# A change to a kernel

A Trainium2 kernel in raw Bass. Each change is traced through the code before it is run; then its result is given, and at the end why.

## The inputs

From the reference program:

~~~python
kernel_name = 'mk_adaln_ffn_d2_seqx_r4_2459a0'
~~~

The reference program's inputs, by name, type and shape:

~~~text
x: float32 [2, 1024, 256]
itok_Sx32_0_1023: int32 [1024, 32]
condB_uprev: float32 [2]
itok_B_0_15: int32 [2]
mask_SxS_bk0: bool [1024, 1024]
mask_Sx32_bk1: bool [1024, 32]
L0_cond_Wq: float32 [256, 256]
L0_cond_bq: float32 [256]
L0_cond_Wk: float32 [256, 256]
L0_cond_bk: float32 [256]
L0_cond_Wv: float32 [256, 256]
L0_cond_bv: float32 [256]
L0_cond_Wo: float32 [256, 256]
L0_cond_bo: float32 [256]
L0_ffn_w1: float32 [256, 1024]
L0_ffn_b1: float32 [1024]
L0_ffn_w2: float32 [1024, 256]
L0_ffn_b2: float32 [256]
L1_cond_fc1_w: float32 [1024, 256]
L1_cond_fc1_b: float32 [1024]
L1_cond_fc2_w: float32 [192, 1024]
L1_cond_fc2_b: float32 [192]
L1_cond_experts_w: float32 [16, 64, 1024]
L1_cond_experts_b: float32 [16, 64]
L1_ffn_router_w: float32 [8, 256]
L1_ffn_expert_weights: float32 [8, 256, 256]
~~~

## The kernel

This version passes the check below. Parts that the changes do not touch are left out, as marked.

~~~python
import concourse.bass as bass
from concourse import mybir
from contextlib import ExitStack
import numpy as np
F32 = mybir.dt.float32
F32R = mybir.dt.float32r
F16 = mybir.dt.float16
BF16 = mybir.dt.bfloat16
I32 = mybir.dt.int32
U8 = mybir.dt.uint8
U32 = mybir.dt.uint32
ALU = mybir.AluOpType
ACT = mybir.ActivationFunctionType
AX = mybir.AxisListType
P = 128
B, S, D, H = 2, 1024, 256, 16
DH = D // H
K_SPARSE = 32
N = B * S
KD = D // P
# ... lines 21 to 24 left out
NE = 8
HG = 4
# ... lines 27 to 36 left out
QC = 512
CHUNKS = N // QC
TT_ = QC // P
UNITS = B * GROUPS
JOBS = 8
# ... lines 42 to 48 stand in the diff
AHEAD_AT = (1, 1, 4, 6)
EARLY_HI, EARLY_LO = (4, 5, 19, 27, 35), (12, 12, 21)
LAG = 12
C_ID, C_HM, C_E8, C_KEY, C_SUM, C_END = 0, 128, 136, 144, 152, 184
NT, NQ = FEW_KEYS // P, S // P
# ... lines 54 to 76 left out
def bass_adaln_ffn(nc, io, out, room, made):
    ctx = ExitStack()
    with ctx:
        def sb(name, shape, dt, at=ctx):
            return at.enter_context(nc.sbuf_tensor(name, shape, dt))
        def sem(name):
            return ctx.enter_context(nc.semaphore(name))
# ... lines 84 to 86 left out
        attT = sb("attT", [P, KD, N], F32)
# ... lines 88 to 110 left out
        L = {k: sem("ld_" + k) for k in ("cst", "ramp", "x0", "x1", "wqkv", "bqkv", "idx", "entries", "u", "small", "cols", "mask")}
        s = {k: sem(k) for k in ("consts_ready", "idx_ready", "lam_exp", "self_setup", "greatest", "greatest_full",
# ... lines 113 to 130 left out
        def way_sem(name):
            if name not in way_sems:
                way_sems[name] = sem("way_" + name)
            return way_sems[name]
        def setup_dve(dve):
            dve.wait_ge(L["idx"], 32)
            nc.vector.scalar_tensor_tensor(idxm[:, :], idx4[:, :], 1.0, msk4[:, :].bitcast(U8),
                                           ALU.add, ALU.mult).then_inc(s["idx_ready"], 1)
            dve.wait_ge(s["idx_ready"], 1)
            nc.vector.tensor_reduce(flags[:, 0:1], idxm[:, :], AX.X, ALU.max).then_inc(s["greatest"], 1)
            dve.wait_ge(s["lam_exp"], 1)
            nc.vector.tensor_scalar(lam[:, 1, :], lam[:, 1, :], LAMBDA_MAX, None, ALU.mult).then_inc(s["self_setup"], 1)
# ... lines 143 to 145 left out
            nc.vector.tensor_scalar(lam[:, 4, :], lam[:, 1, :], 1.0, -1.0, ALU.min, ALU.mult).then_inc(s["self_setup"], 1)
# ... lines 147 to 172 left out
        class Few:
# ... lines 174 to 270 left out
            def misc_order(self):
                order = []
# ... lines 273 to 286 left out
            def prepare(self):
                order = self.misc_order()
# ... lines 289 to 314 left out
            def tensor(self, pe):
                order = self.order
# ... lines 317 to 487 left out
            def act(self, act):
# ... lines 489 to 491 left out
                for what, i in [*self.opening(), *self.due()]:
# ... lines 493 to 541 left out
                    if what == "guard_keys":
# ... lines 543 to 545 left out
                        for h in range(HG):
                            mm = nc.scalar.activation(self.KG[:, i % 2, h, :], self.KT[:, :], ACT.Copy,
                                                      scale=headmask[:, HG * (i % 2) + h:HG * (i % 2) + h + 1])
# ... lines 549 to 580 left out
                    if what == "turn":
                        b, half = divmod(i, GROUPS // 2)
                        for k in range(2):
                            n = 2 * i + k
                            act.wait_ge(self.s["at_full"], n + 1)
                            t0 = b * S + k * 512
# ... lines 587 to 663 left out
        class Attention:
# ... lines 665 to 717 left out
            def compare_act(self, act, m, k):
                def op(eq, one):
# ... lines 720 to 723 left out
                    nc.scalar.activation(apart, iota16[:, 0:self.sh.T], ACT.Abs, bias=one,
                                         scale=-1.0).then_inc(self.s["self_act"], 1)
# ... lines 726 to 983 left out
            def act(self, act):
# ... lines 985 to 990 left out
                for c in range(sh.NC):
# ... lines 992 to 1004 left out
                    for what, i in self.due(c):
# ... lines 1006 to 1051 left out
                        if what == "score":
                            n = u0 * JOBS + i
                            if i % (GROUPS * JOBS) == 0:
# ... lines 1055 to 1060 left out
                                nc.scalar.activation(W[:, :], self.maskT[:, :].bitcast(U8), ACT.Exp, bias=lam[:, 4, b:b + 1],
                                                     scale=lam[:, 3, b:b + 1]).then_inc(self.s["bias_exp"], 1)
# ... lines 1063 to 1080 left out
                        if what == "turn":
                            hg = u0 // 2 + i
                            b, half = divmod(i, GROUPS // 2)
                            for q4 in range(0, sh.NQ, sh.QP):
                                k = hg * (sh.NQ // sh.QP) + q4 // sh.QP
                                act.wait_ge(self.s["at_full"], k + 1)
                                t0 = b * S + c * sh.SQ + q4 * P
# ... lines 1088 to 1107 left out
            def vector(self, dve):
# ... lines 1109 to 1138 left out
                for c in range(sh.NC):
                    u0 = c * UNITS
                    for what, m, k in self.counting(c):
# ... lines 1142 to 1150 left out
                        if what == "counts":
# ... lines 1152 to 1158 left out
                            nc.vector.tensor_scalar(Mneg[:, i * sh.T:(i + 1) * sh.T], cnt, 0.0, -BIG, ALU.is_equal,
                                                    ALU.mult).then_inc(self.s["cnt_out"], 1)
                    for what, i in self.due(c):
# ... lines 1162 to 1178 left out
                        if what == "weigh":
                            n = u0 * JOBS + i
                            r = (n % JOBS) // HG
                            if i % (GROUPS * JOBS) == 0:
# ... lines 1183 to 1185 left out
                                nc.vector.tensor_scalar(W[:, :], W[:, :], lam[:, 5, b:b + 1], None,
                                                        ALU.mult).then_inc(self.s["self_dve"], 1)
                                self.nd += 1
                                dve.wait_ge(self.s["self_dve"], self.nd)
                                nc.vector.scalar_tensor_tensor(W[:, :], self.CT[:, :], lam[:, 2, b:b + 1], W[:, :],
                                                               ALU.mult, ALU.add).then_inc(self.s["w_ready"], 1)
# ... lines 1192 to 1194 left out
                            nc.vector.scalar_tensor_tensor(pr, pr, FMAX, W[:, r * 1024:r * 1024 + 1024], ALU.min,
                                                           ALU.mult).then_inc(self.s["s_prob"], 1)
                        if what == "norm":
# ... lines 1198 to 1200 left out
                            for q4 in range(0, sh.NQ, sh.QP):
# ... lines 1202 to 1208 left out
                                nc.vector.tensor_tensor(o.rearrange("p q (h d) -> p q h d", d=DH), ps[:, :, :, 0:DH],
                                                        rd[:, :, :, None].to_broadcast([P, sh.QP, HG, DH]),
                                                        ALU.mult).then_inc(self.s["on_out"], 1)
# ... lines 1212 to 1230 left out
        class Split:
            def __init__(self, name, shape, at=ctx):
                self.hi = sb(name + "_hi", [P] + shape, F32R, at)
                self.lo = sb(name + "_lo", [P] + shape, F32R, at)
# ... lines 1235 to 1253 left out
        pw = sb("pw", [P, 4], F32)
        y = sb("y", [P, 2, D], F32)
        chosen = y[:, 0, 0:SORTED * 2 * TT_ * NE].rearrange("p (c k t e) -> p c k t e", k=2, t=TT_, e=NE)
        earlier_expert = y[:, 0, 192:256].rearrange("p (e f) -> p e f", f=NE)
        earlier_row = y[:, 1, 0:64].bitcast(BF16)
# ... lines 1259 to 1270 stand in the diff
        with ExitStack() as first_layers:
            Wo = Split("Wo", [KD, D], first_layers)
# ... lines 1273 to 1289 stand in the diff
        at_ = iter(range(0, QC, 32))
        def table(n):
            a = next(at_)
            for _ in range((n - 1) // 32):
# ... lines 1294 to 1300 stand in the diff
        def flat(w, n0, n):
            out = []
            for part in (w.hi, w.lo):
                a = part[:]
                if len(a.shape) == 3:
                    a = a.rearrange("p a b -> p (a b)")
                elif len(a.shape) == 4:
# ... lines 1308 to 1324 left out
        LD = {k: sem(k) for k in ("ld_stage0", "ld_stage1", "w_hi", "w_lo0", "w_lo1", "ld_rw", "ld_residual")}
# ... lines 1326 to 1330 left out
        def load_pieces(sp, which, eid):
            for i in which:
# ... lines 1333 to 1336 left out
                if loads[0] == "fc2b":
                    st = st.rearrange("p (k o) -> p k o", o=P)
                    sp.dma_start(st[:, :, 0:P - PART], io["fc2b"]).then_inc(LD[f"ld_stage{i % 2}"], 16)
                    sp.dma_start(st[:, :, P - PART:P], io["experts"][:, bass.ds(eid[loads[1]], 1), :, :].rearrange(
                        "p a k o -> p (a k) o")).then_inc(LD[f"ld_stage{i % 2}"], 16)
                else:
                    sp.dma_start(st[:, 0:loads[2]], io[loads[0]][:, loads[1]:loads[1] + loads[2]]).then_inc(
                        LD[f"ld_stage{i % 2}"], 16)
        def split_hi(act, which):
            for i in which:
                act.wait_ge(LD[f"ld_stage{i % 2}"], load_values[i])
                hi = pieces[i][1][0]
                nc.scalar.copy(hi, staged[:, i % 2, 0:hi.shape[1]]).then_inc(LD["w_hi"], 1)
        def split_lo(engine, eng, which):
            for i in which:
                eng.wait_ge(LD["w_hi"], i + 1)
                hi, lo = pieces[i][1]
                engine.tensor_tensor(lo, staged[:, i % 2, 0:hi.shape[1]], hi.bitcast(F32),
                                     ALU.subtract).then_inc(LD[f"w_lo{i % 2}"], 1)
        EARLY, LATE = range(len(early)), range(len(early), len(pieces))
# ... lines 1357 to 1367 stand in the diff
        bo, b1, b2, f1b = cols[:, 0:2], cols[:, 2:10], cols[:, 10:12], cols[:, 12:20]
        def dense_jobs():
            n = {"act": 0, "dve": 0}
            def jobs_of(stage, c, which, eng):
                for i in which:
                    yield stage, c, i, eng, n[eng]
                    n[eng] += 1
            yield from jobs_of("ao", 0, range(KD), "act")
            for c in range(CHUNKS + 1):
                if c < CHUNKS:
                    yield from jobs_of("h", c, range(1), "act")
                    if c:
                        yield from jobs_of("rows", c - 1, range(TT // 2), "act")
                    yield from jobs_of("h", c, range(1, KW // 2), "act")
# ... lines 1382 to 1388 stand in the diff
                    if c:
                        yield from jobs_of("rank", c - 1, range(1), "dve")
                    yield from jobs_of("y", c, range(1, KD), "dve")
                    if c == SORTED:
                        yield "blocks", c, 0, "", 0
# ... lines 1394 to 1411 stand in the diff
            if stage in ("ao", "h", "y", "gelu", "c"):
                split_no[stage, c, i] = len(split_no) + 1
        number = {(stage, c, i): n for stage, c, i, e, n in jobs}
        def read_last(c):
            return number["router", c, 0] if c < SORTED else number["experts", c, TT * 5 - 1]
# ... lines 1417 to 1424 left out
        def dense_tensor(pe, part):
            def bank(e, n):
                if n >= 4:
                    pe.wait_ge(d["a_out" if e == "act" else "v_out"], n - 3)
                return (ABANK if e == "act" else VBANK)[n % 4]
            whole = set()
            def weights(name):
                if name not in whole:
                    whole.add(name)
                    for st in range(2):
# ... lines 1435 to 1441 stand in the diff
                if stage == "rows":
                    pe.wait_ge(d["a_out"], number["c", c, KD - 1] + 1)
                    for j in range(2):
                        t = 2 * i + j
                        for k in range(KD):
                            mm = nc.tensor.transpose(ps[:, j * D + k * P:j * D + k * P + P],
                                                     V[:, number["c", c, k] % 3, t * P:t * P + P], ident)
                if stage == "rank":
                    pe.wait_ge(d["picked"], c + 1)
                    if c == 0:
                        pe.wait_ge(d["ld_order"], 48)
# ... lines 1453 to 1457 left out
                if stage == "turned":
                    pe.wait_ge(rows_sem[i % ROW_RING], 16 * (i // ROW_RING + 1))
                    for k in range(KD):
                        mm = nc.tensor.transpose(ps[:, k * P:k * P + P], block_rows[:, i % ROW_RING, k * P:k * P + P], ident)
                if stage == "sorted":
                    weights("ew")
                    if i % REGS == 0:
                        pe.wait_ge(d["blocks_known"], 1)
# ... lines 1466 to 1468 left out
                    pe.wait_ge(d["v_out"], number["turned", c, i] + 1)
# ... lines 1470 to 1520 left out
                mm.then_inc(d["a_full" if e == "act" else "v_full"], 1)
# ... lines 1522 to 1525 left out
        def attention_hi(act, c):
            if c >= 2:
                act.wait_ge(d["v_full"], read_last(c - 2) + 1)
            nc.scalar.copy(cT.hi[:, :, :], attT[:, :, c * QC:(c + 1) * QC]).then_inc(d["at_hi"], 1)
        def dense_act(act, part):
            for stage, c, i, e, n in part:
# ... lines 1532 to 1536 left out
                if stage == "rank":
                    act.wait_ge(d["shared"], c + 1)
                    act.wait_ge(d["a_out"], number["base", c, TT - 1] + 1)
                    for t in range(TT):
                        ins = nc.scalar.activation(kept(c, t), kept(c, t), ACT.Identity, bias=pw[:, t:t + 1])
                    ins.then_inc(d["pw_added"], 1)
# ... lines 1543 to 1545 left out
                if stage == "turned":
                    act.wait_ge(d["v_full"], n + 1)
                    if i >= SPLIT_RING:
                        act.wait_ge(d["a_full"], number["sorted", c, i - SPLIT_RING] + 1)
                    nc.scalar.copy(blockT.hi[:, i % SPLIT_RING, :, :].rearrange("p k t -> p (k t)"),
                                   VBANK[n % 4][:, 0:D]).then_inc(d["block_hi"], 1)
                if e != "act":
# ... lines 1553 to 1567 stand in the diff
                        act.wait_ge(d["at_lo"], c + 1)
                    nc.scalar.copy(kept(c, i), ps[:, 0:D]).then_inc(d["a_out"], 1)
                    continue
                if n >= 3:
                    act.wait_ge(d["parts"], split_of_act[n - 3])
                v = V[:, n % 3, :]
                if stage == "ao":
                    nc.scalar.activation(v, ps, ACT.Identity, bias=bo[:, i:i + 1]).then_inc(d["a_out"], 1)
                if stage == "h":
                    nc.scalar.activation(v, ps, ACT.Relu, bias=b1[:, i:i + 1]).then_inc(d["a_out"], 1)
                    split_hi(act, late_at(stage, c, i))
                if stage == "gelu":
                    nc.scalar.activation(v, ps, ACT.Gelu, bias=f1b[:, i:i + 1]).then_inc(d["a_out"], 1)
                    split_hi(act, late_at(stage, c, i))
                if stage == "c":
                    if c == 0 and i == 0:
                        act.wait_ge(L["small"], 16 * 6)
                    nc.scalar.activation(v, ps, ACT.Identity,
                                         bias=cbias[:, c * QC // S, i:i + 1]).then_inc(d["a_out"], 1)
                    split_hi(act, late_at(stage, c, i))
        split_of_act = []
        for stage, c, i, e, n in jobs:
            if e == "act":
                split_of_act.append(split_no.get((stage, c, i)) or split_of_act[-1])
        def attention_lo(pool, c):
            pool.wait_ge(d["at_hi"], c + 1)
            nc.gpsimd.tensor_tensor(cT.lo[:, :, :], attT[:, :, c * QC:(c + 1) * QC], cT.hi[:, :, :].bitcast(F32),
                                    ALU.subtract).then_inc(d["at_lo"], 1)
        def dense_pool(pool):
            pool.wait_ge(s["attention_done"], 1)
            attention_lo(pool, 1)
            for c in range(SORTED):
                if c + 2 < CHUNKS:
                    attention_lo(pool, c + 2)
                pool.wait_ge(d["a_out"], number["rows", c, TT // 2 - 1] + 1)
# ... lines 1603 to 1621 stand in the diff
                nd[0] += 1
                ins.then_inc(d["self_dense"], 1)
            def settle():
                dve.wait_ge(d["self_dense"], nd[0])
            def split(tile, v, at):
                link(nc.vector.tensor_copy(tile.hi[at], v))
                settle()
                nc.vector.tensor_tensor(tile.lo[at], v, tile.hi[at].bitcast(F32), ALU.subtract).then_inc(d["parts"], 1)
            def find_blocks():
                dve.wait_ge(d["at_lo"], SORTED + 1)
# ... lines 1632 to 1645 left out
                settle()
                link(nc.vector.tensor_tensor(past, blocks_to[:, None, :].to_broadcast([P, BLOCKS, NE]),
                                             block_no[:, :, None].to_broadcast([P, BLOCKS, NE]), ALU.is_le))
                settle()
                link(nc.vector.tensor_reduce(expert_of, past, AX.X, ALU.add))
                passed = scratch[:, 0:BLOCKS * NE].rearrange("p (s e) -> p s e", e=NE)
                link(nc.vector.tensor_tensor(passed, past, blocks_of[:, None, :].to_broadcast([P, BLOCKS, NE]), ALU.mult))
                settle()
                link(nc.vector.tensor_reduce(before_of, passed, AX.X, ALU.add))
                link(nc.vector.tensor_scalar(expert_at[:, 0:BLOCKS], expert_of, float(NE - 1), float(D), ALU.min, ALU.mult))
                link(nc.vector.tensor_scalar(first_row, expert_of, float(NE - 1), float(ROOM), ALU.min, ALU.mult))
                settle()
                link(nc.vector.tensor_tensor(left, block_no, before_of, ALU.subtract))
                settle()
                link(nc.vector.scalar_tensor_tensor(before_of, left, float(P), first_row, ALU.mult, ALU.add))
# ... lines 1661 to 1696 stand in the diff
                    link(nc.vector.tensor_copy(rw[:, :, 0, :], rw_in[:, :, :]))
                    settle()
                    nc.vector.tensor_tensor(rw[:, :, 1, :], rw_in[:, :, :], rw[:, :, 0, :].bitcast(F32),
                                            ALU.subtract).then_inc(d["rw_ready"], 1)
                if e == "act":
                    dve.wait_ge(d["a_out"], n + 1)
                    v = V[:, n % 3, :]
                    if stage == "ao":
                        if c and i == 0:
                            dve.wait_ge(d["a_full"], number["h", c - 1, KW - 1] + 1)
                        split(aoT, v, at)
                    if stage == "h":
                        if c and i == 0:
                            dve.wait_ge(d["a_full"], number["c", c - 1, KD - 1] + 1)
                        split(hT, v, at)
                    if stage == "gelu":
                        if i == 0:
                            dve.wait_ge(d["v_full"], number["y", c, KD - 1] + 1)
                        split(hT, v, at)
                    if stage == "c":
                        if i == 0:
                            dve.wait_ge(d["a_full"], number["ao", min(c + 1, CHUNKS - 1), KD - 1] + 1)
                            if c:
                                dve.wait_ge(d["v_full"], read_last(c - 1) + 1)
# ... lines 1721 to 1725 left out
                dve.wait_ge(d["v_full"], n + 1)
                if stage == "y":
                    if i == 0:
                        dve.wait_ge(LD["ld_residual"], 16 * (c + 1))
                        if c:
                            dve.wait_ge(d["a_full"], number["gelu", c - 1, KW - 1] + 1)
                            dve.wait_ge(d["a_full"], number["base", c - 1, TT - 1] + 1)
                    nc.vector.scalar_tensor_tensor(x1T[:, i, :], ps, b2[:, i:i + 1], x1T[:, i, :],
                                                   ALU.add, ALU.add).then_inc(d["v_out"], 1)
                    dve.wait_ge(d["v_out"], n + 1)
                    split(x1, x1T[:, i, :], at)
                if stage == "router":
# ... lines 1738 to 1742 left out
                    nc.vector.tensor_tensor(lg[:, :, :], both[:, :, 0, :], lg[:, :, :], ALU.add).then_inc(d["v_out"], 1)
# ... lines 1744 to 1749 left out
                    nc.vector.tensor_tensor(dl[:, :, :], lg[:, :, :], top[:, :, 0:1].to_broadcast([P, TT, NE]),
                                            ALU.subtract).then_inc(d["rt_sub"], 1)
# ... lines 1752 to 1758 left out
                    if c < SORTED:
                        settle()
                        if c:
                            dve.wait_ge(d["v_full"], number["rank", c - 1, 0] + 1)
                        nc.vector.tensor_tensor(either_expert, hot[:, 0, :, :].rearrange("p t e -> p (t e)"),
                                                hot[:, 1, :, :].rearrange("p t e -> p (t e)"),
                                                ALU.add).then_inc(d["picked"], 1)
# ... lines 1766 to 1793 left out
                    nc.vector.tensor_tensor(pw[:, :], rt[:, 10, :], rt[:, 11, :], ALU.add).then_inc(d["shared"], 1)
# ... lines 1795 to 1798 left out
                if stage == "turned":
                    dve.wait_ge(d["block_hi"], i + 1)
                    nc.vector.tensor_tensor(blockT.lo[:, i % SPLIT_RING, :, :].rearrange("p k t -> p (k t)"), ps[:, 0:D],
                                            blockT.hi[:, i % SPLIT_RING, :, :].rearrange("p k t -> p (k t)").bitcast(F32),
                                            ALU.subtract).then_inc(d["v_out"], 1)
                if stage == "rank":
# ... lines 1805 to 1811 left out
                    nc.vector.tensor_tensor(lg[:, :, :], held[:, first:first + TT, :],
                                            ps[:, 0:TT * NE].rearrange("p (t e) -> p t e", e=NE), ALU.add).then_inc(d["v_out"], 1)
# ... lines 1814 to 1816 left out
                    settle()
                    for k in range(2):
                        link(nc.vector.tensor_reduce(place[:, c, k, :], oh[:, k, :, :], AX.X, ALU.add))
                    settle()
                    nc.vector.tensor_copy(place_in[:, c, :, :], place[:, c, :, :]).then_inc(d["placed"], 1)
                if stage == "experts":
                    t, j = divmod(i, 5)
# ... lines 1824 to 1830 stand in the diff
                        ins.then_inc(d["v_out"], 1)
                        dve.wait_ge(d["v_out"], n + 1)
                    else:
                        e0 = 2 * (j - 1)
                        link(nc.vector.scalar_tensor_tensor(y[:, k % 2, :], ps[:, 0:D], gate[:, t, e0:e0 + 1],
                                                            y[:, k % 2, :], ALU.mult, ALU.add))
                        settle()
                        nc.vector.scalar_tensor_tensor(y[:, k % 2, :], ps[:, D:2 * D], gate[:, t, e0 + 1:e0 + 2],
                                                       y[:, k % 2, :], ALU.mult, ALU.add).then_inc(d["v_out"], 1)
                        dve.wait_ge(d["v_out"], n + 1)
        def clear_rows(sp):
            for i in range(NE):
                sp.dma_start(room[i * ROOM:(i + 1) * ROOM, :].rearrange("(p r) e -> p (r e)", p=P),
                             io["zeros"]).then_inc(d["cleared_rows"], 16)
        block = ctx.enter_context(nc.Block())
        @block.sync
        def _(sp):
            sp.dma_start(idx4[:, :], io["idx4"]).then_inc(L["idx"], 16)
            sp.dma_start(msk4[:, :], io["msk4"]).then_inc(L["idx"], 16)
            sp.dma_start(lam[:, 0, :], io["u"]).then_inc(L["u"], 16)
            sp.dma_start(cst[:, :], io["consts"]).then_inc(L["cst"], 16)
            sp.dma_start(wqkv, io["wqkv"]).then_inc(L["wqkv"], 16)
            sp.dma_start(bqkv, io["bqkv"]).then_inc(L["bqkv"], 16)
            for b in range(B):
                sp.dma_start(xT[:, :, b * S:(b + 1) * S], io["xT"][:, :, b * S:(b + 1) * S]).then_inc(L[f"x{b}"], 16)
            sp.dma_start(small[:, 0:2], io["expert_id"]).then_inc(L["small"], 16)
            sp.dma_start(cols[:, :], io["cols"]).then_inc(L["cols"], 16)
            sp.wait_ge(L["small"], 16)
            eid = [sp.value_load(small[0:1, b:b + 1], min_val=0, max_val=15) for b in range(B)]
            for b in range(B):
                sp.dma_start(cbias[:, b, 0:1], io["cshared"][:, 0:1], allow_slow_non_contiguous=True).then_inc(L["small"], 16)
                sp.dma_start(cbias[0:64, b, 1:2], io["cshared"][0:64, 1:2], allow_slow_non_contiguous=True).then_inc(L["small"], 16)
            for b in range(B):
                sp.dma_start(cbias[64:128, b, 1:2],
                             io["eb"][bass.ds(eid[b], 1), :].rearrange("a p -> p a"), allow_slow_non_contiguous=True).then_inc(L["small"], 16)
            def loads(att):
# ... lines 1867 to 1870 left out
                sp.dma_start(idx, io["idx"]).then_inc(L["entries"], 16)
                sp.dma_start(idm[:, :, :], io["idm"]).then_inc(L["entries"], 16)
                sp.dma_start(iota16[:, :], io["ramp"]).then_inc(L["ramp"], 16)
                for c in range(att.sh.NC):
                    if c:
                        sp.wait_ge(att.s["bias_exp"], B * c)
                    sp.dma_start(att.maskT[:, :].rearrange("p (t q) -> p t q", q=att.sh.SQ // 4),
                                 io["maskT"][:, :, c * att.sh.SQ // 4:(c + 1) * att.sh.SQ // 4]).then_inc(L["mask"], 16)
                sp.wait_ge(s["attention_done"], 1)
                load_pieces(sp, EARLY, eid)
                clear_rows(sp)
            either(sp, loads)
            load_pieces(sp, LATE[0:2], eid)
            sp.wait_ge(s["attention_done"], 1)
            sp.dma_start(rw_in[:, :, :], io["rw"]).then_inc(LD["ld_rw"], 16)
# ... lines 1886 to 1892 stand in the diff
                if i % REGS == 0:
                    now = regs[0:min(REGS, BLOCKS - i)]
                    sp.load(now, row_at[0:1, i:i + len(now)])
# ... lines 1896 to 1902 stand in the diff
            for stage, c, i, e, n in jobs:
                load_pieces(sp, [k + 2 for k in late_at(stage, c, i) if k + 2 < len(pieces)], eid)
                if stage == "turned":
                    if i == 0:
                        sp.wait_ge(d["blocks_known"], 1)
                        sp.wait_ge(d["scattered"], 16 * 2 * TT * SORTED)
                        sp.wait_ge(d["v_full"], number["y", SORTED, KD - 1] + 1)
                        for j in range(LOAD_AHEAD):
# ... lines 1911 to 1924 stand in the diff
                if stage == "experts" and i % 5 == 4:
                    sp.wait_ge(d["v_out"], n + 1)
                    t0 = (c * TT + i // 5) * P
                    sp.dma_start(out[t0:t0 + P, :], y[:, k % 2, :]).then_inc(d[f"stored{k % 2}"], 16)
# ... lines 1929 to 1935 stand in the diff
                att.pool(pool)
                if att.dense:
                    pool.wait_ge(s["attention_done"], 1)
                    attention_lo(pool, 0)
                    split_lo(nc.gpsimd, pool, EARLY)
# ... lines 1941 to 1980 left out
def _consts():
    c = np.zeros((P, C_END), np.float32)
    p = np.arange(P)
    c[:, C_ID:C_ID + P] = np.eye(P, dtype=np.float32)
    c[:, C_HM:C_HM + 8] = (p[:, None] // DH == np.arange(8)[None, :])
    c[:, C_E8:C_E8 + 8] = np.arange(8)
    c[:, C_KEY:C_KEY + KEY_SETS] = p[:, None] % 32 + 32 * np.arange(KEY_SETS)[None, :] + 1
# ... lines 1988 to 1997 stand in the diff
           L0_ffn_b2, L1_cond_fc1_w, L1_cond_fc1_b, L1_cond_fc2_w, L1_cond_fc2_b, L1_cond_experts_w,
           L1_cond_experts_b, L1_ffn_router_w, L1_ffn_expert_weights):
    import concourse.bacc as bacc
    from concourse.bass_utils import run_bass_kernel_spmd
    def rows(a):
        a = np.asarray(a)
        return np.ascontiguousarray(a.reshape(a.shape[0] // P, P, -1).transpose(1, 0, 2))
    def spread(*vs):
        return np.ascontiguousarray(np.broadcast_to(np.concatenate([np.asarray(v) for v in vs])[None, :],
                                                    (P, sum(v.shape[0] for v in vs))))
# ... lines 2008 to 2015 left out
    arrays = {
# ... lines 2017 to 2019 left out
        "wqkv": rows(np.concatenate([A(L0_cond_Wq).T, A(L0_cond_Wk).T, A(L0_cond_Wv).T], axis=1)),
        "bqkv": spread(L0_cond_bq, L0_cond_bk, L0_cond_bv),
        "idx4": spread_entries(itok_Sx32_0_1023),
        "msk4": spread_entries(mask_Sx32_bk1).view(np.int32),
        "idx": np.ascontiguousarray(A(itok_Sx32_0_1023).reshape(S // P, P, K_SPARSE).transpose(1, 0, 2)),
        "idm": np.ascontiguousarray(A(mask_Sx32_bk1).view(np.int32).reshape(S // P, P, K_SPARSE // 4).transpose(1, 0, 2)),
# ... lines 2026 to 2032 stand in the diff
        "cshared": np.ascontiguousarray(fc2b.T),
        "eb": A(L1_cond_experts_b),
        "WoT": rows(A(L0_cond_Wo).T).reshape(P, -1),
        "w1": rows(L0_ffn_w1).reshape(P, -1),
        "maskT": rows(np.ascontiguousarray(A(mask_SxS_bk0).T).view(np.int32)),
        "w2": rows(L0_ffn_w2).reshape(P, -1),
        "fc1": rows(A(L1_cond_fc1_w).T).reshape(P, -1),
        "fc2a": np.ascontiguousarray(rows(A(L1_cond_fc2_w).T)[:, :, 0:P]).reshape(P, -1),
        "fc2b": np.ascontiguousarray(rows(A(L1_cond_fc2_w).T)[:, :, P:SHARED]),
        "experts": np.ascontiguousarray(A(L1_cond_experts_w).transpose(2, 0, 1).reshape(KW, P, 16, PART).transpose(1, 2, 0, 3)),
        "rw": rows(A(L1_ffn_router_w).T),
        "ew": rows(A(L1_ffn_expert_weights).transpose(1, 0, 2).reshape(D, NE * D)).reshape(P, -1),
    }
    nc = bacc.Bacc("TRN2", target_bir_lowering=False, num_devices=1)
# ... lines 2047 to 2054 stand in the diff
~~~

## The check

Each version is built for the chip and then run in the instruction-level simulator with its race detector on. The run must end, and the outputs must be finite and agree with the reference within bounds. A version can fail by a data race, a semaphore race, a deadlock, NaN or inf, wrong values, a read of memory that it has not written, or a refusal by the build. The simulator fills memory that was never written with NaN and refuses most reads of bytes that still belong to an earlier tile. The race detector takes semaphore waits and drains, with what follows from them, as order. Queue order serves between TensorE's matmuls and transposes, except in the row-tile case below; on another engine it does not order a compute instruction's write after an earlier compute instruction's read, whatever the distance. It also counts as data races, when nothing orders them, two engines on one PSUM bank and 32-partition quadrant, reads included; two matmuls from different row tiles of one tiling mode into one bank and quadrant; and two Pool instructions in which different Q7 cores both read or both write the same 16 partitions, the cores being counted from each operand's start partition. A wait on an engine's compute instruction covers its earlier compute instructions. Most reads of SBUF or PSUM bytes last written under another tensor's name are refused, padding included.

## Change 1, to the kernel above

~~~diff
--- before.py
+++ after.py
@@ -42,7 +42,9 @@
 SORTED = CHUNKS - 1
 ROOM = SORTED * QC
 BLOCKS = 2 * ROOM // P + NE - 1
-BLOCK_AHEAD, LOAD_AHEAD, ROW_RING, SPLIT_RING, OUT_PAIRS, REGS = 3, 5, 6, 4, 3, 8
+BLOCK_AHEAD, LOAD_AHEAD, ROW_RING, SPLIT_RING, OUT_RING, REGS = 5, 8, 16, 6, 7, 8
+ROW = D + 2
+EXPERTS_AT = (9, 13, 17, 21, 25)
 OF_POOL = (3, 8, 13, 18, 23, 28)
 OF_ACT = (4, 10, 16, 22, 27)
 NUMBER = {"_pool": len(OF_POOL), "_act": len(OF_ACT), "_dve": K_SPARSE - len(OF_POOL) - len(OF_ACT)}
@@ -1259,12 +1261,12 @@
         every_row = y[:, 1, 64:128].bitcast(BF16)
         full_blocks = y[:, 1, 128:128 + ROOM // P]
         block_no = y[:, 1, 144:144 + BLOCKS]
-        either_expert = y[:, 1, 192:208].bitcast(BF16)
-        crow = sb("crow", [P, TT_, D], F32)
+        result_row = y[:, 1, 176:176 + SORTED * 2 * TT_].rearrange("p (c k t) -> p c k t", k=2, t=TT_)
+        either_expert = y[:, 1, 208:224].bitcast(BF16)
+        crow = sb("crow", [P, TT_, ROW], F32)
         held = sb("held", [P, SORTED * TT_ + 1, NE], F32)
         place = sb("place", [P, SORTED, 2, TT_], F32)
         place_in = sb("place_in", [P, SORTED, 2, TT_], U32)
-        place_out = sb("place_out", [P, SORTED, 2, TT_], U32)
         share = sb("share", [P, SORTED, 2, TT_], F32)
         if nc.sbuf_base < attention_end:
             sb("gap", [P, (attention_end - nc.sbuf_base + 3) // 4], F32)
@@ -1273,17 +1275,16 @@
             w1 = Split("w1", [KD, WIDTH], first_layers)
             w2 = Split("w2", [KW, D], first_layers)
             first_layers_end = nc.sbuf_base
-        block_rows = sb("block_rows", [P, ROW_RING, D], F32)
-        blockT = Split("blockT", [SPLIT_RING, KD, P])
-        block_out = sb("block_out", [P, OUT_PAIRS, 2, D], F32)
-        back = sb("back", [P, (first_layers_end - nc.sbuf_base) // (4 * D), D], F32)
+        with ExitStack() as blocks:
+            block_rows = sb("block_rows", [P, ROW_RING, ROW], F32, blocks)
+            blockT = Split("blockT", [SPLIT_RING, KD, P], blocks)
+            block_out = sb("block_out", [P, OUT_RING, D], F32, blocks)
+        back = sb("back", [P, SORTED, 2, TT_ * D], F32)
+        sb("rest", [P, (first_layers_end - nc.sbuf_base) // 4], F32)
         staged = sb("staged", [P, 2, 1024], F32)
         def kept(c, t):
             a = c * QC + t % 2 * D
             return attT[:, t // 2, a:a + D]
-        def returned(j):
-            n = back.shape[1]
-            return back[:, j, :] if j < n else staged[:, (j - n) // 4, (j - n) % 4 * D:((j - n) % 4 + 1) * D]
         tables = [attT[:, k, SORTED * QC:(SORTED + 1) * QC] for k in range(KD)]
         past = tables[0][:, 0:BLOCKS * NE].rearrange("p (s e) -> p s e", e=NE)
         scratch = tables[0][:, 256:512]
@@ -1294,7 +1295,7 @@
                 next(at_)
             return tables[1][:, a:a + n]
         rows_of, blocks_of, blocks_before, blocks_to = table(NE), table(NE), table(NE), table(NE)
-        expert_of, before_of, first_row, left, moved = table(BLOCKS), table(BLOCKS), table(BLOCKS), table(BLOCKS), table(NE)
+        expert_of, before_of, first_row, left = table(BLOCKS), table(BLOCKS), table(BLOCKS), table(BLOCKS)
         over = table(NE * (ROOM // P)).rearrange("p (e j) -> p e j", e=NE)
         expert_at = table(32).bitcast(I32)
         row_at = table(32).bitcast(I32)
@@ -1357,11 +1358,11 @@
         d = {k: sem(k) for k in (
             "a_full", "a_out", "v_full", "v_out", "parts", "at_hi", "at_lo",
             "rt_exp", "rt_sub", "rw_ready", "self_dense", "stored0", "stored1",
-            "ld_order", "cleared_rows", "picked", "placed", "scattered", "blocks_known", "placed_out", "block_hi", "mixed",
+            "ld_order", "cleared_rows", "picked", "placed", "tailed", "scattered", "blocks_known", "block_hi", "mixed",
             "stored_mixed", "shared", "pw_added")}
         rows_sem = [sem(f"block_in{i}") for i in range(ROW_RING)]
-        out_sem = [sem(f"block_stored{i}") for i in range(OUT_PAIRS)]
-        back_sem = [sem(f"back{i}") for i in range(TT_)]
+        out_sem = [sem(f"block_sent{i}") for i in range(ROW_RING)]
+        back_sem = [sem(f"back{i}") for i in range(SORTED)]
         TT = QC // P
         ABANK = RING
         VBANK = [psO[:, 0, :], psO[:, 1, :], psM[:, 0, :], psM[:, 1, :]]
@@ -1382,7 +1383,7 @@
                     if c:
                         yield from jobs_of("base", c - 1, range(TT), "act")
                     yield from jobs_of("h", c, range(KW // 2, KW), "act")
-                if c:
+                if 0 < c < CHUNKS:
                     yield from jobs_of("router", c - 1, range(1), "dve")
                 if c < CHUNKS:
                     yield from jobs_of("y", c, range(1), "dve")
@@ -1394,18 +1395,27 @@
                     if c + 1 < CHUNKS:
                         yield from jobs_of("ao", c + 1, range(KD), "act")
                     yield from jobs_of("gelu", c, range(KW), "act")
+                    yield from jobs_of("c", c, range(KD), "act")
                     if c == SORTED:
                         for i in range(BLOCKS + BLOCK_AHEAD):
                             if i < BLOCKS:
                                 yield from jobs_of("turned", c, range(i, i + 1), "dve")
+                            if i == BLOCK_AHEAD - 1:
+                                yield from jobs_of("router", c, range(1), "dve")
                             if i >= BLOCK_AHEAD:
                                 yield from jobs_of("sorted", c, range(i - BLOCK_AHEAD, i - BLOCK_AHEAD + 1), "act")
-                    yield from jobs_of("c", c, range(KD), "act")
+                            if i - BLOCK_AHEAD in EXPERTS_AT:
+                                j = EXPERTS_AT.index(i - BLOCK_AHEAD)
+                                yield from jobs_of("experts", c, range(j, j + 1), "dve")
                 else:
-                    for t in range(TT):
+                    for t in range(len(EXPERTS_AT) // 5, TT):
                         yield from jobs_of("experts", c - 1, range(5 * t, 5 * t + 5), "dve")
-                        for i in range(SORTED * t, SORTED * (t + 1)):
-                            yield "mix", i // TT, i, "", 0
+                        if t == 1:
+                            yield "bring", SORTED, 0, "", 0
+                        if t == TT - 2:
+                            yield "mix", 0, 0, "", 0
+                    for i in range(1, SORTED):
+                        yield "mix", i, 0, "", 0
         jobs = list(dense_jobs())
         split_no = {}
         for stage, c, i, e, n in jobs:
@@ -1435,7 +1445,7 @@
                         pe.wait_ge(LD[f"w_lo{st}"], (ready_at[name] + 1 - st) // 2)
             block_expert = []
             for stage, c, i, e, n in part:
-                if stage in ("mix", "blocks"):
+                if stage in ("mix", "blocks", "bring"):
                     continue
                 ps = bank(e, n)
                 cols_ = slice(i * P, i * P + P)
@@ -1553,15 +1563,16 @@
                     continue
                 act.wait_ge(d["a_full"], n + 1)
                 if stage == "sorted":
-                    pair = i // 2
-                    if pair >= OUT_PAIRS and i % 2 == 0:
-                        act.wait_ge(out_sem[pair % OUT_PAIRS], 16 * (pair // OUT_PAIRS))
-                    nc.scalar.copy(block_out[:, pair % OUT_PAIRS, i % 2, :], ps[:, 0:D]).then_inc(d["a_out"], 1)
+                    if i >= OUT_RING:
+                        act.wait_ge(out_sem[(i - OUT_RING) % ROW_RING], 16 * ((i - OUT_RING) // ROW_RING + 1))
+                    act.wait_ge(rows_sem[i % ROW_RING], 16 * (i // ROW_RING + 1))
+                    nc.scalar.activation(block_out[:, i % OUT_RING, :], ps[:, 0:D], ACT.Copy,
+                                         scale=block_rows[:, i % ROW_RING, D + 1:D + 2]).then_inc(d["a_out"], 1)
                     continue
                 if stage == "rows":
                     if c and i == 0:
                         act.wait_ge(d["scattered"], 16 * 2 * TT * c)
-                    nc.scalar.copy(crow[:, 2 * i:2 * i + 2, :].rearrange("p t e -> p (t e)"), ps).then_inc(d["a_out"], 1)
+                    nc.scalar.copy(crow[:, 2 * i:2 * i + 2, 0:D], ps.rearrange("p (t e) -> p t e", e=D)).then_inc(d["a_out"], 1)
                     continue
                 if stage == "base":
                     if i == 0:
@@ -1603,19 +1614,23 @@
                 pool.wait_ge(d["placed"], c + 1)
                 if c == 0:
                     pool.wait_ge(d["cleared_rows"], 16 * NE)
-                for t in range(TT):
-                    for k in range(2):
+                    pool.wait_ge(d["ld_order"], 48)
+                for k in range(2):
+                    if c or k:
+                        pool.wait_ge(d["scattered"], 16 * TT * (2 * c + k))
+                    nc.gpsimd.tensor_copy(crow[:, :, D].bitcast(U32), result_row[:, c, k, :]).then_inc(d["tailed"], 1)
+                    nc.gpsimd.tensor_copy(crow[:, :, D + 1], share[:, c, k, :]).then_inc(d["tailed"], 1)
+                    pool.wait_ge(d["tailed"], 2 * (2 * c + k + 1))
+                    for t in range(TT):
                         nc.gpsimd.indirect_dma_start(
                             room[:, :], bass.IndirectOffsetOnAxis(ap=place_in[:, c, k, t:t + 1], axis=0),
                             crow[:, t, :], None).then_inc(d["scattered"], 16)
-            pool.wait_ge(d["placed_out"], 1)
-            for i in range(OUT_PAIRS):
-                pool.wait_ge(out_sem[i], 16 * len(range(i, (BLOCKS + 1) // 2, OUT_PAIRS)))
-            for i in range(SORTED * TT):
-                for k in range(2):
-                    nc.gpsimd.indirect_dma_start(
-                        returned(2 * i + k), None, made[:, :],
-                        bass.IndirectOffsetOnAxis(ap=place_out[:, i // TT, k, i % TT:i % TT + 1], axis=0)).then_inc(back_sem[i // SORTED], 16)
+            for i in range(BLOCKS):
+                pool.wait_ge(rows_sem[i % ROW_RING], 16 * (i // ROW_RING + 1))
+                pool.wait_ge(d["a_out"], number["sorted", SORTED, i] + 1)
+                nc.gpsimd.indirect_dma_start(
+                    made[:, :], bass.IndirectOffsetOnAxis(ap=block_rows[:, i % ROW_RING, D:D + 1].bitcast(U32), axis=0),
+                    block_out[:, i % OUT_RING, :], None).then_inc(out_sem[i % ROW_RING], 16)
         def dense_vector(dve, part, links):
             nd = [links]
             def link(ins):
@@ -1661,36 +1676,24 @@
                 settle()
                 nc.vector.tensor_scalar(row_at[:, 0:BLOCKS], before_of, float(NE * ROOM - P), None,
                                         ALU.min).then_inc(d["blocks_known"], 1)
-                link(nc.vector.scalar_tensor_tensor(moved, blocks_before, float(P), held[:, 0, :], ALU.mult, ALU.subtract))
-                settle()
-                every = SORTED * 2 * TT
-                shifted = scratch[:, 0:every * NE].rearrange("p (a e) -> p a e", e=NE)
-                link(nc.vector.tensor_tensor(shifted, chosen.rearrange("p c k t e -> p (c k t) e"),
-                                             moved[:, None, :].to_broadcast([P, every, NE]), ALU.mult))
-                settle()
-                link(nc.vector.tensor_reduce(first_row[:, 0:every], shifted, AX.X, ALU.add))
-                settle()
-                nc.vector.tensor_tensor(place_out.rearrange("p c k t -> p (c k t)"), place.rearrange("p c k t -> p (c k t)"),
-                                        first_row[:, 0:every], ALU.add).then_inc(d["placed_out"], 1)
             for stage, c, i, e, n in part:
                 at = (ALL, i, ALL)
                 if stage == "blocks":
                     find_blocks()
                     continue
                 if stage == "mix":
-                    if i == 0:
+                    if c == 0:
                         dve.wait_ge(d["pw_added"], SORTED)
-                    dve.wait_ge(back_sem[i // SORTED], 32 * SORTED)
-                    o = kept(c, i % TT)
+                    dve.wait_ge(back_sem[c], 32)
+                    o = attT[:, :, c * QC:(c + 1) * QC]
                     for k in range(2):
-                        settle()
-                        ins = nc.vector.scalar_tensor_tensor(o, returned(2 * i + k), share[:, c, k, i % TT:i % TT + 1], o,
-                                                             ALU.mult, ALU.add)
+                        ins = nc.vector.tensor_tensor(o, o, back[:, c, k, :].rearrange("p (a n) -> p a n", a=KD), ALU.add)
                         if k == 0:
                             link(ins)
+                            settle()
                     ins.then_inc(d["mixed"], 1)
                     continue
-                if stage in ("sorted", "rows", "base"):
+                if stage in ("sorted", "rows", "base", "bring"):
                     continue
                 if (stage, c, i) == ("y", 0, 0):
                     dve.wait_ge(LD["ld_rw"], 16)
@@ -1824,7 +1827,8 @@
                     k = (c - SORTED) * TT + t
                     if j == 0:
                         if k == 0:
-                            dve.wait_ge(d["placed_out"], 1)
+                            dve.wait_ge(d["blocks_known"], 1)
+                            dve.wait_ge(d["tailed"], 4 * SORTED)
                         if k >= 2:
                             dve.wait_ge(d[f"stored{k % 2}"], 16 * (k // 2))
                         ins = nc.vector.tensor_scalar(y[:, k % 2, :], ps[:, 0:D], pw[:, t:t + 1], None, ALU.add)
@@ -1886,7 +1890,7 @@
             sp.dma_start(x1T[:, :, :], io["xT"][:, :, 0:QC]).then_inc(LD["ld_residual"], 16)
             sp.dma_start(earlier_expert.rearrange("p e f -> p (e f)"), io["order"][:, 0:64]).then_inc(d["ld_order"], 16)
             sp.dma_start(y[:, 1, 0:128].bitcast(BF16), io["order16"]).then_inc(d["ld_order"], 16)
-            sp.dma_start(y[:, 1, 128:192], io["order"][:, 64:128]).then_inc(d["ld_order"], 16)
+            sp.dma_start(y[:, 1, 128:200], io["order"][:, 64:136]).then_inc(d["ld_order"], 16)
             regs = [sp.alloc_register(f"block_row{j}") for j in range(REGS)]
             first_rows = {}
             def block_rows_in(i):
@@ -1896,7 +1900,7 @@
                     for j, r in enumerate(now):
                         first_rows[j] = sp.snap(r, min_val=0, max_val=NE * ROOM - P)
                 if i >= ROW_RING:
-                    sp.wait_ge(d["v_full"], number["turned", SORTED, i - ROW_RING] + 1)
+                    sp.wait_ge(out_sem[i % ROW_RING], 16 * (i // ROW_RING))
                 sp.dma_start(block_rows[:, i % ROW_RING, :], room[bass.ds(first_rows[i % REGS], P), :]).then_inc(
                     rows_sem[i % ROW_RING], 16)
             k = 0
@@ -1911,14 +1915,21 @@
                             block_rows_in(j)
                     if i + LOAD_AHEAD < BLOCKS:
                         block_rows_in(i + LOAD_AHEAD)
-                if stage == "sorted" and (i % 2 or i == BLOCKS - 1):
-                    sp.wait_ge(d["a_out"], n + 1)
-                    pair, m = i // 2, i % 2 + 1
-                    sp.dma_start(made[2 * pair * P:(2 * pair + m) * P, :].rearrange("(b p) e -> p b e", p=P),
-                                 block_out[:, pair % OUT_PAIRS, 0:m, :]).then_inc(out_sem[pair % OUT_PAIRS], 16)
+                if stage == "bring":
+                    for j in range(ROW_RING):
+                        sp.wait_ge(out_sem[j], 16 * len(range(j, BLOCKS, ROW_RING)))
+                    sp.wait_ge(d["a_out"], number["sorted", c, BLOCKS - 1] + 1)
+                    for j in range(SORTED):
+                        for m in range(2):
+                            a = P + m * ROOM + j * QC
+                            sp.dma_start(back[:, j, m, :].rearrange("p (t e) -> p t e", e=D),
+                                         made[a:a + QC, :].rearrange("(t p) e -> p t e", p=P)).then_inc(back_sem[j], 16)
                 if stage == "mix":
-                    sp.wait_ge(d["mixed"], i + 1)
-                    sp.dma_start(out[i * P:i * P + P, :], kept(c, i % TT)).then_inc(d["stored_mixed"], 16)
+                    sp.wait_ge(d["mixed"], c + 1)
+                    for a in range(KD):
+                        t0 = c * QC + a * 2 * P
+                        sp.dma_start(out[t0:t0 + 2 * P, :].rearrange("(t p) e -> p t e", p=P),
+                                     attT[:, a, c * QC:(c + 1) * QC].rearrange("p (t e) -> p t e", e=D)).then_inc(d["stored_mixed"], 16)
                 if (stage, i) == ("base", TT - 1):
                     sp.wait_ge(d["a_full"], n + 1)
                     sp.dma_start(x1T[:, :, :], io["xT"][:, :, (c + 1) * QC:(c + 2) * QC]).then_inc(LD["ld_residual"], 16)
@@ -1929,7 +1940,7 @@
                     k += 1
             for i in range(2):
                 sp.wait_ge(d[f"stored{i}"], 16 * (k // 2))
-            sp.wait_ge(d["stored_mixed"], 16 * SORTED * TT)
+            sp.wait_ge(d["stored_mixed"], 16 * SORTED * KD)
         @block.gpsimd
         def _(pool):
             def work(att):
@@ -1988,10 +1999,13 @@
     c[:, C_SUM:C_SUM + 32] = (p[:, None] % 32 == np.arange(32)[None, :])
     return c
 def _order():
-    a = np.zeros((P, 128), np.float32)
+    a = np.zeros((P, 136), np.float32)
     a[:, 0:64] = np.tril(np.ones((NE, NE)), -1).reshape(1, -1)
     a[:, 64:64 + ROOM // P] = P * np.arange(ROOM // P)
     a[:, 80:80 + BLOCKS] = np.arange(BLOCKS)
+    for i in range(SORTED * 2 * TT_):
+        c, k, t = i // (2 * TT_), i // TT_ % 2, i % TT_
+        a[:, 112 + i] = P + k * ROOM + c * QC + t * P + np.arange(P)
     return a, np.concatenate([np.triu(np.ones((P, P), np.float32), 1), np.ones((P, P), np.float32)], axis=1)
 def kernel(x, itok_Sx32_0_1023, condB_uprev, itok_B_0_15, mask_SxS_bk0, mask_Sx32_bk1, L0_cond_Wq, L0_cond_bq,
            L0_cond_Wk, L0_cond_bk, L0_cond_Wv, L0_cond_bv, L0_cond_Wo, L0_cond_bo, L0_ffn_w1, L0_ffn_b1, L0_ffn_w2,
@@ -2026,7 +2040,7 @@
         "u": spread(condB_uprev),
         "order": _order()[0],
         "order16": _order()[1].astype(mybir.dt.np(BF16)),
-        "zeros": np.zeros((P, ROOM * D // P), np.float32),
+        "zeros": np.zeros((P, ROOM * ROW // P), np.float32),
         "expert_id": np.ascontiguousarray(A(itok_B_0_15).reshape(1, B)),
         "cols": np.ascontiguousarray(np.concatenate(
             [column(L0_cond_bo), column(L0_ffn_b1), column(L0_ffn_b2), column(L1_cond_fc1_b)], axis=1)),
@@ -2047,8 +2061,8 @@
     io = {k: nc.dram_tensor(k + "_dram", v.shape, mybir.dt.from_np(v.dtype), kind="ExternalInput").ap()
           for k, v in arrays.items()}
     out = nc.dram_tensor(_OUT, (N, D), F32, kind="ExternalOutput").ap()
-    room = nc.dram_tensor("expert_rows", (NE * ROOM, D), F32, kind="Internal").ap()
-    made = nc.dram_tensor("expert_results", (BLOCKS * P, D), F32, kind="Internal").ap()
+    room = nc.dram_tensor("expert_rows", (NE * ROOM, ROW), F32, kind="Internal").ap()
+    made = nc.dram_tensor("expert_results", (P + 2 * ROOM, D), F32, kind="Internal").ap()
     bass_adaln_ffn(nc, io, out, room, made)
     r = run_bass_kernel_spmd(nc, [{k + "_dram": v for k, v in arrays.items()}], core_ids=[0])
     return r.results[0][_OUT].reshape(B, S, D)
~~~

### Trace

1. Hunks in order:
   - Ring constants: BLOCK_AHEAD 5, LOAD_AHEAD 8, ROW_RING 16, SPLIT_RING 6, OUT_RING 7. `ROW` and `EXPERTS_AT` are new.
   - `y` tables move, `crow` is widened, `place_out` is dropped.
   - `back` is laid over block buffers; `returned` and `moved` go.
   - `tailed` replaces `placed_out`; `out_sem` becomes 16 and `back_sem` 3.
   - Job order changes: `c` earlier, router 3 and experts t=0 among blocks, then `bring`.
   - ACT scales by column D+1 and fills 0:D of `crow`.
   - Pool writes tails and scatters results into `made`.
   - DVE mixes whole chunks. Sync waits, loads, `bring` and stores change.
   - `_order`, `zeros`, `room` and `made` change shape.

2. Constants: CHUNKS=4, SORTED=3, ROOM=1536, BLOCKS=24+7=31, ROW=258, TT=4. `zeros` has 1536*258/128=3096 columns; `clear_rows` needs 12 rows of 258, also 3096. The shapes agree, and the tails of unused rows are zero rather than unwritten.

3. Table positions in `y[:, 1]`: `block_no` takes 144:175, `result_row` 176:200, `either_expert` 208:224 (32 bf16). The load writes 128:200 from order columns 64:136, so order 112 lands at 176. Nothing overlaps. Three order loads still give 48, which Pool awaits.

4. Space: Wo takes 4096 bytes, w1 16384 and w2 16384, 36864 in all. New blocks: rows 16*1032=16512, blockT 12288, block_out 7168, sum 35968, which fits under `first_layers_end`. `back` takes 24576 and `rest` 12288, so `staged` starts where the first layers end. `crow` grows by 32 bytes while `place_out` frees 96.

5. Can `back` be written while block buffers are in use? `bring` waits each `out_sem[j]` for its full count: 32 for j=0..14, 16 for j=15. It also waits the last `sorted` a_out. Those cover the scatter sources and offsets, ACT's scale reads, and through ACT's `a_full` the PE reads of `blockT`. Each of six DMAs fills one [4,256] part of `back`, so mix reads only bytes written under that name. The two DMAs per chunk match the wait for 32.

6. Tails: at c=0,k=0 Pool makes two copies, waits `tailed` 2, then issues four scatters (64). At k=1 it waits 64 before rewriting. At c=2,k=1 it waits 16*4*5=320; the final tailed is 12 and scattered 384. ACT's next-chunk wait is 128*c, unchanged in meaning. ACT writes columns 0:256 and Pool 256 and 257, disjoint. The float row number is converted into a U32 view. `share` comes from DVE, whose `placed` follows rank; the line writing it is left out. These Pool copies start at partition 0 on both operands, so no Q7 core crosses.

7. Block ring: block 16 loads only after `out_sem[0]` is 16, which follows Pool's scatter of block 0, itself after `a_out` of sorted 0. ACT at sorted 7 waits `out_sem[0]` 16; at sorted 23 it waits `out_sem[0]` 32. At 30 it waits slot 23%16=7 for 32. Two scatters with the same semaphore cannot be open together, because the later load waits for the earlier one.

8. Deadlock? Sync at turned 8 asks for block 16 and waits for scatter 0. PE emits sorted 0 after turned 5, whose load was issued at the start. At turned 22 the request is block 30, which waits scatter 14, from sorted 14 at trip 19. All good. Turned i waits sorted i-6, emitted one trip earlier. `blockT` therefore closes too.

9. Router 3 comes at trip 4, experts 0 to 4 at trips 14, 18, 22, 26, 30. `c` 3 now precedes them, so their input is complete. Experts 0 overwrites `y[:, 0]`, where `chosen` lives; DVE waits `blocks_known` and `tailed` 12, covering table reads on DVE and Pool's `result_row`. The tail loop runs t=1..3, so all 20 experts numbers exist, and k in the sync loop still counts 0..3. The find_blocks tables sit in attT chunk 3, which router and experts lines shown do not write.

10. Operands: ACT Copy with a [P,1] scale has the form used for `KG`. The offset column is bitcast to U32, one per partition. Of the added instructions only those of ACT read PSUM; Pool gets SBUF and DRAM. The mix operands are both [P,2,512], and `kept` order (t//2, t%2) equals the flat t*256 order of `back`. The three mixes wait `pw_added` 3 once. Six output DMAs give 96, matching 16*SORTED*KD.

11. Values: order gives P+k*ROOM+c*QC+t*P+p, and `bring` reads P+m*ROOM+j*QC onward, the same rows. Largest is 3199 within 3200. Share multiplies the expert result before two additions, the same sum as before. Padding has offset 0 and scale 0 and writes row 0, never read.

12. Do scatters into `made` collide? Padding rows of several blocks all target row 0. Blocks past the last one needed have `expert_of` capped at 7 and `left` restarting at 0, so they repeat expert 7's first rows and write its results again. The Trainium skill says two DMAs are not ordered by engine or queue, and that a repeated index keeps one writer. The bytes are equal in every case, so values hold. Scatters seven apart are ordered by the `block_out` wait; nearer ones are not. Whether the detector resolves indirect targets row by row is not shown. The passing code has eight unordered scatters into `room` on distinct rows, which shows only that whole-tensor overlap is not charged. This stays open.

13. Weighing: space, rings, tails, aliasing and values close. The riskiest access is the near scatters on equal rows of `made`; its bytes are identical, and row 0 is unread while `bring` waits every `out_sem`. A detector charging indirect rows would give a data race. Semaphore growth (about 23) has no total on the printed lines. The forecast is a pass, with that race as the main doubt.

Verdict before the run: it passes the check (chance of passing: 66 in 100).

### Result

The version failed with a data race.

~~~text
RaceCondition: Single-core race (core 0)
WRITE(expert_results) without proper synchronization with prior op WRITE(expert_results) that updates block_sent2 to 16, but this WRITE only waited on block_sent2 >= 0. Both are SDMA packets (numbered per (queue, engine) ring, over the whole run, in the order their producers registered them): prior is packets on SWDGE queue 0 (qPoolDynamic) engines 10,11,12,13,14,15 (#26 on engine 0); current is packets on SWDGE queue 0 (qPoolDynamic) engines 8,9,10,11,12,13,14,15 (#30 on engine 0): the two DMAs spray these bytes over their engines differently (or the simulator does not know which engine moves [cut]
Prior Instruction I-656 :  PL DMACopy out=[dt.float32@expert_results_set:[[256, 3200], [1, 256]]] in=[dt.float32@block_out_set+512:[[1792, 128], [1, 256]], dt.uint32@block_rows_set+772:[[4128, 128], [1, 1]], R[Pool_last_index_654]] queue=qPoolDynamic mode=Copy oob_is_err=True cce_op=AluOpType.bypass single_packet=False ant_dge_precooked=False  update:S[block_sent2]+=16
Current Instruction I-676 :  PL DMACopy out=[dt.float32@expert_results_set:[[256, 3200], [1, 256]]] in=[dt.float32@block_out_set+1536:[[1792, 128], [1, 256]], dt.uint32@block_rows_set+1804:[[4128, 128], [1, 1]], R[Pool_last_index_674]] queue=qPoolDynamic mode=Copy oob_is_err=True cce_op=AluOpType.bypass single_packet=False ant_dge_precooked=False  update:S[block_sent6]+=16
~~~

## Trying a fix

Step 12 found this and left it open: offsets 512/772 and 1536/1804 mark scatters 2 and 6, four apart, so only `block_sent2 >= 0` was waited. Waiting for the preceding scatter's completion on Pool orders every pair, zero-row padding and expert-7 repeats alike; the message is cut.

~~~diff
--- before.py
+++ after.py
@@ -1629,4 +1629,6 @@
                 pool.wait_ge(rows_sem[i % ROW_RING], 16 * (i // ROW_RING + 1))
                 pool.wait_ge(d["a_out"], number["sorted", SORTED, i] + 1)
+                if i:
+                    pool.wait_ge(out_sem[(i - 1) % ROW_RING], 16 * ((i - 1) // ROW_RING + 1))
                 nc.gpsimd.indirect_dma_start(
                     made[:, :], bass.IndirectOffsetOnAxis(ap=block_rows[:, i % ROW_RING, D:D + 1].bitcast(U32), axis=0),
~~~

Each scatter now starts after its predecessor's 16 increments, so all 31 are ordered, whichever rows they share. The next increment of a waited `out_sem` belongs to a scatter issued later by Pool, so the count is exact, and no cycle arises because a scatter in flight waits for nobody. Remaining risk: a second fault in the moved router, `bring` or the mixes, or repeated rows within one DMA, which the message did not charge. Chance of passing: 80 in 100.

The patched version passed the check.

The run confirms that ordering the scatters into `made` closes the race; the patched version was not run on a chip. The wait cures that fault but adds more order than needed: scatters that share no row also wait, so their overlap is given up. Padding rows within one scatter still repeat row 0, where no wait can go between them; padding rows of `room` that store row numbers of `made` distinct within each block would mend that.

## Why change 1 failed

The check asks for an order between two writes of one memory, equal bytes or not. The 3072 routed rows need at least 24 blocks, so blocks 2 and 6 are not spare, and only their padding, aimed at row 0, can overlap. The nearest reuse wait links scatters seven apart (`i - OUT_RING`); before the change plain stores put each block's padding in its own rows of `made`.

On a chip (not run) the code indicates no wrong output: row 0 is never read, and repeated expert 7 rows carry equal results.

The trace in hindsight. Step 12 saw both overlaps and that near scatters are unordered, then left the matter open with "Whether the detector resolves indirect targets row by row is not shown"; step 13 leaned on identical bytes.

The evidence was in step 12's own next sentence. The passing code issues eight unordered scatters into `room`. A detector charging the whole tensor would have refused them, so one that follows indirect writes must resolve rows, and then row 0 collides. The check states no exemption for equal or unread bytes. A pass needed a detector blind to indirect writes, or inputs that leave no two unordered scatters with a row in common; nothing printed supported either.

Step 13's semaphore growth is 22, not about 23: `out_sem` +13, `rows_sem` +10, `back_sem` -1, with `tailed` replacing `placed_out`. The ring counts of step 7 hold, and they already showed that scatters fewer than seven apart had no wait between them.

To carry over. When a change turns contiguous stores into scatters driven by stored row numbers, work out where padding rows and spare blocks point: two unordered scatters that write one row are a race to the check even if the bytes match or are never read.
